# A change to a kernel

A Trainium2 kernel in raw Bass. Each change is traced through the code before it is run; then its result is given, and at the end why.

## The inputs

The reference program's inputs, by name, type and shape:

~~~text
x: float32 [8, 256, 512]
ctx_2048: float32 [8, 256, 512]
mask_BxS2_ff1: float32 [8, 256]
L0_xattn_Wq: float32 [512, 512]
L0_xattn_bq: float32 [512]
L0_xattn_Wk: float32 [512, 512]
L0_xattn_bk: float32 [512]
L0_xattn_Wv: float32 [512, 512]
L0_xattn_bv: float32 [512]
L0_xattn_Wqf: float32 [64, 32]
L0_xattn_Wkf: float32 [64, 32]
L0_xattn_Wo: float32 [512, 512]
L0_xattn_bo: float32 [512]
L0_ffn_w_gate: float32 [2048, 512]
L0_ffn_w_up: float32 [2048, 512]
L0_ffn_w_down: float32 [512, 2048]
L0_ffn_subln_weight: float32 [2048]
~~~

## The kernel

This version passes the check below.

~~~python
from contextlib import ExitStack
import numpy as np
import concourse.bass as bass
from concourse import mybir
from concourse.alu_op_type import AluOpType as ALU
ACT = mybir.ActivationFunctionType
F32 = mybir.dt.float32
F32R = mybir.dt.float32r
BF16 = mybir.dt.bfloat16
AX_X = mybir.AxisListType.X
RADD = bass.bass_isa.ReduceOp.add
P = 128
NB = 8
T = 256
H = 512
KC = H // P
NP = 8
FI = 2048
HF = FI // 2
VW = 66
VP = 68
NT = NB * T // P
WARM = 7
Y_ON_DVE = (26, 30)
YK_ON_DVE = (26, 30, 31)
HIGH_BANKS = (27, 29, 31)
HALVED = (14, 15)
TAIL = "D10 G12.0:a Q0123 K MG12.0:b,G12.1,D11 S0 S1 G13.0 G13.1 G14.0 G14.1 G15.0 G15.1 D12 D13 D14 D15"
MAGIC = 12582912.0
class Plan:
    def __init__(self):
        self.steps = []
        self.index = {}
    def add(self, lane, name, cost, waits, fn, dma=None):
        waits = [w for w in waits if w]
        for w in waits:
            assert w in self.index, (name, w)
        assert name not in self.index, name
        self.index[name] = len(self.steps)
        self.steps.append((lane, name, cost, waits, fn, dma))
        return name
    def queues(self):
        n = len(self.steps)
        users = [[] for _ in range(n)]
        missing = [0] * n
        due = [0.0] * n
        lanes = {}
        for i, (lane, _, _, waits, _, _) in enumerate(self.steps):
            lanes.setdefault(lane, []).append(i)
            ws = {self.index[w] for w in waits}
            missing[i] = len(ws)
            for w in ws:
                users[w].append(i)
        need = [1e9] * n
        t = 0.0
        for i in lanes["pe"]:
            need[i] = t
            t += self.steps[i][2]
        for i in reversed(range(n)):
            _, _, cost, _, _, dma = self.steps[i]
            for u in users[i]:
                need[i] = min(need[i], need[u] - cost - (0.1 if dma is None else 2.0))
        open_ = {lane: [i for i in q if not missing[i]] for lane, q in lanes.items()}
        head = 0
        free = {lane: 1.9 if lane == "act" else 0.0 for lane in lanes}
        out = {lane: [] for lane in lanes}
        moved = 0.0
        for _ in range(n):
            best = None
            for lane, q in open_.items():
                if lane == "pe":
                    if head < len(lanes["pe"]) and not missing[lanes["pe"][head]]:
                        i = lanes["pe"][head]
                    else:
                        continue
                elif q:
                    i = min(q, key=lambda j: (max(due[j], free[lane] + 0.2), need[j], j))
                else:
                    continue
                t = max(due[i], free[lane])
                if best is None or (t, i) < best[:2]:
                    best = (t, i, lane)
            t, i, lane = best
            if lane == "pe":
                head += 1
            else:
                open_[lane].remove(i)
            _, name, cost, _, _, dma = self.steps[i]
            out[lane].append(i)
            if dma is None:
                free[lane] = t + cost
                end = t + cost + 0.1
            else:
                free[lane] = t + 0.1
                moved = max(moved, t + 1.3) + cost
                end = moved + 1.2
            for u in users[i]:
                missing[u] -= 1
                due[u] = max(due[u], end)
                if not missing[u] and self.steps[u][0] != "pe":
                    open_[self.steps[u][0]].append(u)
        return out
    def emit(self, nc, block, sems, dma_sems):
        order = self.queues()
        wanted = {w for s in self.steps for w in s[3]}
        at = {}
        for lane, q in order.items():
            count = 0
            for i in q:
                _, name, _, _, _, dma = self.steps[i]
                if dma is None:
                    if name in wanted:
                        count += 1
                        at[name] = (sems[lane], count)
        issued = {}
        for lane, q in order.items():
            for i in q:
                _, name, _, _, _, dma = self.steps[i]
                if dma is not None:
                    issued[dma] = issued.get(dma, 0) + 16
                    at[name] = (dma_sems[dma], issued[dma])
        def run(lane, eng):
            seen = {}
            for i in order.get(lane, []):
                _, name, _, waits, fn, dma = self.steps[i]
                need = {}
                for w in waits:
                    s, v = at[w]
                    if need.get(s, (0, None))[0] < v:
                        need[s] = (v, w)
                for s, (v, _) in need.items():
                    if seen.get(s, 0) < v:
                        eng.wait_ge(s, v)
                        seen[s] = v
                last = fn(eng)
                if dma is not None:
                    last.then_inc(dma_sems[dma], 16)
                elif name in at:
                    last.then_inc(sems[lane], 1)
        block.tensor(lambda e: run("pe", e))
        block.scalar(lambda e: run("act", e))
        block.vector(lambda e: run("dve", e))
        block.gpsimd(lambda e: run("pool", e))
        def sync(e):
            run("sp", e)
            e.wait_ge(dma_sems["out"], issued["out"])
        block.sync(sync)
def xattn_bitffn_kernel(nc, x_d, ctx_d, wk_d, wv_d, wq_d, wo_d, feat_d, small_d, bv_d, bo_d, g_d, wg_d, wu_d, wd_d, out_d):
    pl = Plan()
    add = pl.add
    dma_names = ["xqT0", "xqT1", "xqT2", "yqT0", "yqT1", "yqT2", "yqT3"] + [f"yqH{i}.{hh}" for i in HALVED for hh in range(2)]
    with ExitStack() as es:
        def sb(name, shape, dt):
            return es.enter_context(nc.sbuf_tensor(name, shape, dt))
        ps = es.enter_context(nc.psum_tensor("ps", [P, 8, 512], F32))
        wqh = sb("wqh", [P, KC, H], F32R)
        wql = sb("wql", [P, KC, H], F32R)
        woh = sb("woh", [P, KC, H], F32R)
        wol = sb("wol", [P, KC, H], F32R)
        fth = sb("fth", [P, 384], F32R)
        ftl = sb("ftl", [P, 512], F32R)
        tern = [sb(n, [P, 4 * FI], BF16) for n in ("tg", "tu", "td")]
        kvc = sb("kvc", [P, NB, NP, 33], F32)
        g_b = sb("g_b", [P, FI], F32)
        bo_b = sb("bo_b", [P, H], F32)
        small = sb("small", [P, 152], F32)
        eye, bq, bk, mask = small[:, 0:128], small[:, 128:132], small[:, 132:136], small[:, 136:152]
        xs = sb("xs", [P, NT, H], F32)
        qoh = sb("qoh", [P, 1024], F32R)
        qol = sb("qol", [P, 1024], F32R)
        xn = sb("xn", [P, 2, H], F32)
        cm = sb("cm", [P, 2], F32)
        wsum = sb("wsum", [P, 12], F32)
        wst = sb("wst", [P, 16], F32)
        st = sb("st", [P, 2, NT, 6], F32)
        mv = sb("mv", [P, 2, NT, 2], F32)
        lnv = sb("lnv", [P, 2, NT], F32)
        rstd = sb("rstd", [P, 2, NT], F32)
        tk = sb("tk", [P, 18, NT], F32)
        dn = sb("dn", [P, 2, 16], F32)
        rd = sb("rd", [P, 2, 16], F32)
        AM, SXI, SX, SX3, CC, C2, S0, S1, SS, VE, RS, CRS, M0, M1, MX, SYI, SO, KK = range(18)
        sy = sb("sy", [P, NT], F32)
        top = es.enter_context(ExitStack())
        aph = top.enter_context(nc.sbuf_tensor("aph", [P, 2048], F32R))
        apl = top.enter_context(nc.sbuf_tensor("apl", [P, 2048], F32R))
        with ExitStack() as early:
            def sbk(name, shape, dt):
                return early.enter_context(nc.sbuf_tensor(name, shape, dt))
            craw = sbk("craw", [P, 2, KC * T], F32)
            wkh = sbk("wkh", [P, KC, H], F32R)
            wkl = sbk("wkl", [P, KC, H], F32R)
            kp = sbk("kp", [P, 2, 1024], F32)
            vt = sbk("vt", [P, 4, NP, VP], F32)
            fpd = sbk("fpd", [P, 256], F32R)
            bv_b = bo_b
            fraw = kp[:, 0, 0:640]
        def sbt(name, shape, dt):
            return top.enter_context(nc.sbuf_tensor(name, shape, dt))
        kvh = sbt("kvh", [P, NP, VW], F32R)
        kvl = sbt("kvl", [P, NP, VW], F32R)
        qy = sbt("qy", [P, 1024], F32R)
        rb = sbt("rb", [P, HF], F32)
        zb = sbt("zb", [P, 3, HF], F32)
        xq32 = sbt("xq32", [P, H], F32)
        xqb = sbt("xqb", [P, H], BF16)
        xqT = sbt("xqT", [P, 3, KC, P], BF16)
        yqb = sbt("yqb", [P, FI], BF16)
        yqT2 = sbt("yqT", [P, 2, 16, P], BF16)
        top.close()
        yqTe = sb("yqTe", [P, 2, 16, P], BF16)
        rbe = sb("rbe", [P, HF], F32)
        zbe = sb("zbe", [P, HF], F32)
        LATE = NT - 3
        zuser = {}
        for u in range(2 * NT):
            zuser[u] = u % 3 if u < 2 * NT - 6 else {26: 2, 27: 3, 28: 0, 29: 1, 30: 2, 31: 3}[u]
        def zbuf(u):
            z = zuser[u]
            before = [w for w in range(u) if zuser[w] == z]
            return zbe[:, :] if z == 3 else zb[:, z, :], before[-1] if before else None
        def yqT(i):
            return yqTe[:, i - LATE, :, :] if i in (LATE, LATE + 1) else yqT2[:, i % 2, :, :]
        def f32(ap):
            return ap.bitcast(F32)
        def dma(name, mb, waits, out, in_, sem):
            if sem not in dma_names:
                dma_names.append(sem)
            return add("sp", name, 2.9 * mb, waits, lambda e: e.dma_start(out, in_), sem)
        def mm(name, cost, waits, out, lhsT, rhs, start, stop):
            return add("pe", name, cost, waits, lambda e: e.matmul(out, lhsT, rhs, start=start, stop=stop))
        def act(name, cost, waits, out, in_, func, **kw):
            return add("act", name, cost, waits, lambda e: e.activation(out, in_, func, **kw))
        def tt(lane, name, cost, waits, out, a, b, op):
            return add(lane, name, cost, waits, lambda e: e.tensor_tensor(out, a, b, op))
        def ts(lane, name, cost, waits, out, a, s1, s2, op0, op1):
            return add(lane, name, cost, waits, lambda e: e.tensor_scalar(out, a, s1, s2, op0, op1))
        def stt(name, cost, waits, out, a, s, b, op0, op1):
            return add("dve", name, cost, waits, lambda e: e.scalar_tensor_tensor(out, a, s, b, op0, op1))
        def recip(name, cost, waits, out, a):
            return add("dve", name, cost, waits, lambda e: e.reciprocal(out, a))
        def products(tag, cost, waits, out, left, right, first=True, last=True):
            (lh, ll), (rh, rl) = left, right
            mm(tag + ".0", cost, waits, out, lh, rh, first, False)
            mm(tag + ".1", cost, [], out, lh, rl, False, False)
            return mm(tag + ".2", cost, [], out, ll, rh, False, last)
        add("pool", "cm0", 0.05, [], lambda e: e.memset(cm[:, 0:1], MAGIC))
        add("pool", "cm1", 0.05, [], lambda e: e.memset(cm[:, 1:2], -0.5))
        add("pool", "ones", 0.2, [], lambda e: e.memset(vt[:, :, :, 32:34], 1.0))
        slot = [xs[:, 4 * s:4 * s + 4, :].rearrange("p a b -> p (a b)") for s in range(4)]
        slot_user = [[], [], [], []]
        def load_slot(name, s, src):
            return dma(name, 1.0, slot_user[s], slot[s], src, f"slot{s}")
        def split(tag, s, n, hi, lo, loads, war=()):
            w = FI // n
            slot_user[s] = []
            for h in range(n):
                c = slice(w * h, w * h + w)
                waits = [loads[h % len(loads)], *war]
                hh = act(f"{tag}.hi{h}", 0.06 + w * 8.7e-4, waits, hi[:, c], slot[s][:, c], ACT.Copy)
                slot_user[s].append(tt("dve", f"{tag}.lo{h}", 0.07 + w * 1.04e-3, [hh] + waits, lo[:, c], slot[s][:, c], f32(hi[:, c]), ALU.subtract))
            return slot_user[s]
        def flat(t):
            return t[:, :, :].rearrange("p a b -> p (a b)")
        bank_user = {b: [] for b in range(8)}
        listed = []
        turn = [0]
        end1 = "at1.7.2"
        def ctx_load(b, n=1):
            w = KC * T // n
            for h in range(n):
                c = slice(w * h, w * h + w)
                dma(f"ctx{b}.in{h}", 0.5 / n, ctx_lo[b - 2] if b > 1 else [], craw[:, b % 2, c], ctx_d[b][:, c], f"ctx{b % 2}.{h}")
        def ctx_split(b, n=1):
            war = [f"v{b - 2}.1.3.2"] if b > 1 else []
            w = KC * T // n
            ctx_lo[b] = []
            for h in range(n):
                o = slice(w * h, w * h + w)
                c = slice(1024 * (b % 2) + w * h, 1024 * (b % 2) + w * h + w)
                act(f"ctx{b}.hi{h}", 0.06 + w * 8.7e-4, [f"ctx{b}.in{h}"] + war, aph[:, c], craw[:, b % 2, o], ACT.Copy)
                ctx_lo[b].append(tt("dve", f"ctx{b}.lo{h}", 0.07 + w * 1.04e-3, [f"ctx{b}.in{h}", f"ctx{b}.hi{h}"] + war, apl[:, c], craw[:, b % 2, o], f32(aph[:, c]), ALU.subtract))
        ctx_lo = {}
        cw = [slice(H * c, H * c + H) for c in range(KC)]
        def load_piece(c):
            dma(f"Wk.in{c}", 0.25, [], slot[0][:, cw[c]], wk_d[:, cw[c]], f"Wk{c}")
        def load_values(c):
            dma(f"Wv.in{c}", 0.25, [], slot[1][:, cw[c]], wv_d[:, cw[c]], f"Wv{c}")
        ctx_load(0, 4)
        for c in range(KC):
            load_piece(c)
        dma("small", 0.1, [], small[:, :], small_d, "small")
        dma("feat", 0.25, [], fraw, feat_d, "feat")
        for c in range(KC):
            load_values(c)
        dma("bv", 0.25, [], bv_b[:, :], bv_d, "bv")
        ctx_load(1)
        load_slot("Wq", 2, wq_d)
        ctx_split(0, 4)
        Wk_lo = split("Wk", 0, KC, flat(wkh), flat(wkl), [f"Wk.in{c}" for c in range(KC)])
        act("feat.hi", 0.52, ["feat"], fth[:, :], fraw[:, 0:384], ACT.Copy)
        act("fpad.hi", 0.4, ["feat"], fpd[:, :], fraw[:, 384:640], ACT.Copy)
        tt("dve", "fpad.lo", 0.4, ["fpad.hi"], ftl[:, 256:512], fraw[:, 384:640], f32(fpd[:, :]), ALU.subtract)
        tt("dve", "feat.lo", 0.4, ["feat.hi"], ftl[:, 0:256], fraw[:, 0:256], f32(fth[:, 0:256]), ALU.subtract)
        Wv_lo = split("Wv", 1, KC, flat(woh), flat(wol), [f"Wv.in{c}" for c in range(KC)])
        Wq_lo = split("Wq", 2, 2, flat(wqh), flat(wql), ["Wq"])
        dma("g", 1.0, [], g_b[:, :], g_d, "g")
        raw_d = [wg_d, wu_d, wd_d]
        chunk_slot = [3, 0, 1, 2]
        def ternary_load(w):
            for c in range(4):
                s = chunk_slot[c]
                ld = load_slot(f"w{w}.{c}", s, raw_d[w][:, c * 2048:c * 2048 + 2048])
                act(f"w{w}.{c}.abs", 1.85, [ld], tern[w][:, c * 2048:c * 2048 + 2048], slot[s], ACT.Abs, accum_out=wsum[:, 4 * w + c:4 * w + c + 1])
        def ternary(w):
            q = 4 * w
            add("dve", f"w{w}.sum", 0.07, [f"w{w}.{c}.abs" for c in range(4)],
                lambda e: e.tensor_reduce(wst[:, q:q + 1], wsum[:, q:q + 4], AX_X, ALU.add))
            add("pool", f"w{w}.all", 0.4, [f"w{w}.sum"],
                lambda e: e.partition_all_reduce(wst[:, q + 1:q + 2], wst[:, q:q + 1], P, RADD))
            ts("pool", f"w{w}.mean", 0.25, [f"w{w}.all"], wst[:, q + 2:q + 3], wst[:, q + 1:q + 2], 1.0 / (FI * H), 1e-5, ALU.mult, ALU.max)
            recip(f"w{w}.scale", 0.07, [f"w{w}.mean"], wst[:, q + 3:q + 4], wst[:, q + 2:q + 3])
            for c in range(4):
                s = chunk_slot[c]
                t = tern[w][:, c * 2048:c * 2048 + 2048]
                act(f"w{w}.{c}.fma", 1.95, [f"w{w}.scale", f"w{w}.{c}.abs", "cm0"], slot[s], slot[s], ACT.Identity, scale=wst[:, q + 3:q + 4], bias=cm[:, 0:1])
                ts("dve", f"w{w}.{c}.min", 1.13, [f"w{w}.{c}.fma"], t, slot[s], MAGIC, 1.0, ALU.subtract, ALU.min)
                slot_user[s] = [f"w{w}.{c}.min"]
                add("dve", f"w{w}.{c}.tern", 0.6, [f"w{w}.{c}.min"], lambda e, t=t: e.tensor_scalar(t, t, -1.0, None, ALU.max))
        Mg, Mu, Md = wst[:, 2:3], wst[:, 6:7], wst[:, 10:11]
        CW = wst[:, 12:13]
        def biased(tag, oqs, outs, k, bias, copy=None):
            for oq, src in zip(oqs, outs):
                act(f"{tag}.{oq}.hi", 0.4, [k, "small"], qoh[:, T * oq:T * oq + T], src, ACT.Identity, bias=bias[:, oq:oq + 1])
                if copy is not None:
                    act(f"{tag}.{oq}.copy", 0.4, [k, "small"], copy[:, T * oq:T * oq + T], src, ACT.Identity, bias=bias[:, oq:oq + 1])
            los = []
            copies = [f"{tag}.{oq}.copy" for oq in oqs] if copy is not None else []
            for oq, src in zip(oqs, outs):
                qs = slice(T * oq, T * oq + T)
                los.append(stt(f"{tag}.{oq}.lo", 0.4, [f"{tag}.{oqs[-1]}.hi", f"{tag}.{oq}.hi", k, "small"] + copies, qol[:, qs], src, bias[:, oq:oq + 1], f32(qoh[:, qs]), ALU.add, ALU.subtract))
            return los
        def keys(b):
            c0 = 1024 * (b % 2)
            first = b == 0
            banks = (0, 1, 2, 3) if first else (2, 2, 3, 3) if b % 2 else (0, 0, 1, 1)
            order = [(oq, kc) for kc in range(1, KC) for oq in range(4)] if first else [(oq, kc) for oq in range(4) for kc in range(KC)]
            outs = [ps[:, banks[oq], 256 * (0 if first else oq % 2):256 * (0 if first else oq % 2) + 256] for oq in range(4)]
            if first:
                for z, waits in enumerate((["ctx0.hi0", "Wk.hi0"], [ctx_lo[0][0]], [Wk_lo[0]])):
                    for oq in range(4):
                        ws = slice(P * oq, P * oq + P)
                        left, right = (wkl if z == 2 else wkh)[:, 0, ws], (apl if z == 1 else aph)[:, c0:c0 + T]
                        mm(f"kT0.{oq}.0.{z}", 0.1077, waits if oq == 0 else [], outs[oq], left, right, z == 0, False)
            for oq, kc in order:
                waits = [ctx_lo[b][kc * len(ctx_lo[b]) // KC], Wk_lo[kc]]
                if kc == 0 and oq % 2 == 0:
                    waits += bank_user[banks[oq]]
                ws = slice(P * oq, P * oq + P)
                cs = slice(c0 + T * kc, c0 + T * kc + T)
                k = products(f"kT{b}.{oq}.{kc}", 0.1077, waits, outs[oq], (wkh[:, kc, ws], wkl[:, kc, ws]), (aph[:, cs], apl[:, cs]), kc == 0, kc == KC - 1)
                if kc == KC - 1 and (first or oq % 2):
                    oqs = (oq,) if first else (oq - 1, oq)
                    bank_user[banks[oq]] = biased(f"kT{b}", oqs, [outs[z] for z in oqs], k, bk)
        def values(b, t):
            c0 = 1024 * (b % 2)
            out = ps[:, 4 + t, :]
            calls = []
            for kc in range(KC):
                cs = slice(c0 + T * kc + P * t, c0 + T * kc + P * t + P)
                for z in range(3):
                    def call(kc=kc, cs=cs, z=z):
                        waits = [Wv_lo[kc]] + ctx_lo[b] + (bank_user[4 + t] if kc == z == 0 else [])
                        left, right = apl if z == 2 else aph, wol if z == 1 else woh
                        last = kc == KC - 1 and z == 2
                        k = mm(f"v{b}.{t}.{kc}.{z}", 0.2138, waits, out, left[:, cs], right[:, kc, :], kc == z == 0, last)
                        if last:
                            dst = vt[:, (2 * b + t) % 4, :, :].rearrange("p a (c d) -> p a c d", c=2)[:, :, :, 0:32]
                            src = out.rearrange("p (a c d) -> p a c d", a=NP, c=2)
                            bvv = bv_b[:, :].rearrange("p (a c d) -> p a c d", a=NP, c=2)
                            bank_user[4 + t] = [tt("dve", f"v{b}.{t}.rows", 0.62, [k, "bv", "ones"], dst, src, bvv, ALU.add)]
                    calls.append(call)
            return calls
        def features(b):
            for t in range(2):
                for hf in range(2):
                    bank = (2 - 2 * t if b % 2 == 0 else 2 * t) + hf
                    for q in (2 * hf, 2 * hf + 1):
                        out = ps[:, bank, 256 * (q % 2):256 * (q % 2) + 256]
                        i = 2 * b + t
                        waits = [f"kT{b}.{q}.lo", "feat.lo"] + (bank_user[bank] if q % 2 == 0 else [])
                        qs = slice(T * q + P * t, T * q + P * t + P)
                        k = products(f"kf{i}.{q}", 0.1077, waits, out, (qoh[:, qs], qol[:, qs]), (fth[:, 0:256], ftl[:, 0:256]))
                    bank_user[bank] = [ts("dve", f"kf{i}.{hf}.rows", 0.66, [k, "small", "fpad.lo"], kp[:, t, 512 * hf:512 * hf + 512], ps[:, bank, :], 0.0, mask[:, i:i + 1], ALU.max, ALU.mult)]
        def kv(b):
            calls = []
            for half in range(2):
                for pr in range(4 * half, 4 * half + 4):
                    for t in range(2):
                        def call(half=half, pr=pr, t=t):
                            i = 2 * b + t
                            waits = [f"kf{i}.{half}.rows", f"v{b}.{t}.rows"] + (bank_user[6 + half] if pr % 4 == t == 0 else [])
                            out = ps[:, 6 + half, VW * (pr % 4):VW * (pr % 4) + VW]
                            k = mm(f"kv{b}.{pr}.{t}", 0.214, waits, out, kp[:, t, P * pr:P * pr + P], vt[:, i % 4, pr, 0:VW], t == 0, t == 1)
                            if pr % 4 == 3 and t == 1:
                                src = ps[:, 6 + half, 0:4 * VW].rearrange("p (c d) -> p c d", c=4)
                                for nm, r, c in (("even", 0, 0), ("odd", 64, 33)):
                                    act(f"kv{b}.{half}.{nm}", 0.3, [k], kvc[r:r + 64, b, 4 * half:4 * half + 4, :], src[r:r + 64, :, c:c + 33], ACT.Copy)
                                bank_user[6 + half] = [f"kv{b}.{half}.even", f"kv{b}.{half}.odd"]
                        calls.append(call)
            return calls
        Mg, Mu, Md = wst[:, 2:3], wst[:, 6:7], wst[:, 10:11]
        CW = wst[:, 12:13]
        def biased(tag, oqs, outs, k, bias, copy=None):
            for oq, src in zip(oqs, outs):
                act(f"{tag}.{oq}.hi", 0.4, [k, "small"], qoh[:, T * oq:T * oq + T], src, ACT.Identity, bias=bias[:, oq:oq + 1])
                if copy is not None:
                    act(f"{tag}.{oq}.copy", 0.4, [k, "small"], copy[:, T * oq:T * oq + T], src, ACT.Identity, bias=bias[:, oq:oq + 1])
            los = []
            copies = [f"{tag}.{oq}.copy" for oq in oqs] if copy is not None else []
            for oq, src in zip(oqs, outs):
                qs = slice(T * oq, T * oq + T)
                los.append(stt(f"{tag}.{oq}.lo", 0.4, [f"{tag}.{oqs[-1]}.hi", f"{tag}.{oq}.hi", k, "small"] + copies, qol[:, qs], src, bias[:, oq:oq + 1], f32(qoh[:, qs]), ALU.add, ALU.subtract))
            return los
        def bank():
            if listed:
                return listed.pop(0)
            turn[0] += 1
            return 4 + (turn[0] - 1) % 4
        def ln_stats(w, i, ready):
            add("dve", f"ln{w}.{i}.bst", 0.61, ready, lambda e: e.bn_stats(st[:, w, i, :], xs[:, i, :]))
            add("dve", f"ln{w}.{i}.agg", 0.08, [f"ln{w}.{i}.bst"], lambda e: e.bn_aggr(mv[:, w, i, :], st[:, w, i, :]))
            ts("pool", f"ln{w}.{i}.var", 0.25, [f"ln{w}.{i}.agg"], lnv[:, w, i:i + 1], mv[:, w, i, 1:2], 1.0, 1e-5, ALU.mult, ALU.add)
            return tt("pool", f"ln{w}.{i}.rstd", 0.47, [f"ln{w}.{i}.var", "cm1"], rstd[:, w, i:i + 1], lnv[:, w, i:i + 1], cm[:, 1:2], ALU.pow)
        def ln1(a):
            for t in range(2):
                i = 2 * a + t
                r = ln_stats(0, i, [f"x{a}"])
                war = [f"oT{i - 2}.3"] if a else [f"warm{WARM - 1}"]
                ts("dve", f"xn{i}", 0.34, [r, f"ln0.{i}.agg"] + war, xn[:, t, :], xs[:, i, :], mv[:, 0, i, 0:1], rstd[:, 0, i:i + 1], ALU.subtract, ALU.mult)
        def transposes(tag, t, waits):
            b = bank()
            for kc in range(KC):
                out, src = ps[:, b, P * kc:P * kc + P], xn[:, t, P * kc:P * kc + P]
                add("pe", f"{tag}.{kc}", 0.11, (waits + bank_user[b] + ["small"]) if kc == 0 else [], lambda e, out=out, src=src: e.transpose(out, src, eye))
            return b, f"{tag}.3"
        def s1(a, t):
            i = 2 * a + t
            b, k = transposes(f"xT{i}", t, [f"xn{i}"])
            src = ps[:, b, :].rearrange("p (a c) -> p a c", a=KC)
            def cols(z):
                return z[:, 0:1024].rearrange("p (a c) -> p a c", a=KC)[:, :, P * t:P * t + P]
            act(f"xT{i}.hi", 0.5, [k], cols(aph), src, ACT.Copy)
            bank_user[b] = [tt("dve", f"xT{i}.lo", 0.62, [k, f"xT{i}.hi"], cols(apl), src, f32(cols(aph)), ALU.subtract)]
        def s2(a, halves=range(2)):
            for o2 in halves:
                b = bank()
                for oq in (2 * o2, 2 * o2 + 1):
                    out = ps[:, b, 256 * (oq % 2):256 * (oq % 2) + 256]
                    ws = slice(P * oq, P * oq + P)
                    for kc in range(KC):
                        waits = []
                        if kc == 0:
                            waits = Wq_lo + [f"xT{2 * a}.lo", f"xT{2 * a + 1}.lo"] + (bank_user[b] if oq % 2 == 0 else [])
                        cs = slice(T * kc, T * kc + T)
                        k = products(f"qT{a}.{oq}.{kc}", 0.1077, waits, out, (wqh[:, kc, ws], wql[:, kc, ws]), (aph[:, cs], apl[:, cs]), kc == 0, kc == KC - 1)
                bank_user[b] = biased(f"qT{a}", (2 * o2, 2 * o2 + 1), [ps[:, b, 0:256], ps[:, b, 256:512]], k, bq, qy if a > 1 else None)
                if a > 1:
                    qs = slice(512 * o2, 512 * o2 + 512)
                    dma(f"qx{a}.{o2}", 0.125, bank_user[b], f32(qoh[64:128, qs]), f32(qol[0:64, qs]), f"qx{o2}")
                    dma(f"qy{a}.{o2}", 0.125, bank_user[b], f32(qy[0:64, qs]), f32(qol[64:128, qs]), f"qy{o2}")
        def features_of(a):
            return (flat(wkh), flat(wkl)) if a == 0 else (aph[:, :], apl[:, :])
        def s3(a, quads=range(4)):
            fh, fl = features_of(a)
            for q in quads:
                b = bank()
                for hf in range(2):
                    out = ps[:, b, 256 * hf:256 * hf + 256]
                    one = slice(P * hf, P * hf + P)
                    qs = slice(T * q, T * q + T)
                    war = bank_user[b] if hf == 0 else []
                    if a < 2:
                        k = products(f"qf{a}.{q}.{hf}", 0.1077, [f"qT{a}.{q}.lo"] + war, out, (fpd[:, one], ftl[:, 256 + P * hf:384 + P * hf]), (qoh[:, qs], qol[:, qs]))
                    else:
                        both = qy if hf else qoh
                        mm(f"qf{a}.{q}.{hf}.0", 0.1077, [f"qx{a}.{q // 2}", f"qy{a}.{q // 2}"] + war, out, fth[:, 256:384], both[:, qs], True, False)
                        k = mm(f"qf{a}.{q}.{hf}.1", 0.1077, [], out, ftl[:, 256 + P * hf:384 + P * hf], both[:, qs], False, True)
                cs = slice(512 * q, 512 * q + 512)
                act(f"qf{a}.{q}.hi", 0.5, [k], fh[:, cs], ps[:, b, :], ACT.Relu)
                bank_user[b] = [stt(f"qf{a}.{q}.lo", 0.62, [k, f"qf{a}.{q}.hi"], fl[:, cs], ps[:, b, :], 0.0, f32(fh[:, cs]), ALU.max, ALU.subtract)]
        def kv_blocks(a):
            war = [f"at{2 * a - 1}.7.2"] if a else []
            for nm, r, c in (("even", 0, 0), ("odd", 64, 33)):
                src = kvc[r:r + 64, a, :, :]
                hi, lo = kvh[r:r + 64, :, c:c + 33], kvl[r:r + 64, :, c:c + 33]
                act(f"kvh{a}.{nm}", 0.4, [f"kv{a}.0.{nm}", f"kv{a}.1.{nm}", "kvh0"] + war, hi, src, ACT.Copy)
                tt("dve", f"kvl{a}.{nm}", 0.35, [f"kvh{a}.{nm}", "kvl0"] + war, lo, src, f32(hi), ALU.subtract)
        def s4(a, t, cost=0.032):
            i = 2 * a + t
            calls = []
            for half in range(2):
                def first(half=half):
                    return bank()
                cell = {}
                for p4 in range(4):
                    pr = 4 * half + p4
                    cs = slice(T * pr + P * t, T * pr + P * t + P)
                    for z in range(3):
                        def call(half=half, pr=pr, p4=p4, z=z, cs=cs, cell=cell):
                            waits = []
                            if p4 == 0 and z == 0:
                                cell["b"] = bank()
                                waits = bank_user[cell["b"]] + [f"kvl{a}.even", f"kvl{a}.odd"]
                            if z == 0 and pr % 2 == 0:
                                waits = waits + [f"qf{a}.{pr // 2}.lo"]
                            b = cell["b"]
                            out = ps[:, b, VP * p4:VP * p4 + VW]
                            left = features_of(a)[z == 2]
                            right = kvl if z == 1 else kvh
                            mm(f"at{i}.{pr}.{z}", cost, waits, out, left[:, cs], right[:, pr, :], z == 0, z == 2)
                            if p4 == 3 and z == 2:
                                rows(half, b, f"at{i}.{pr}.{z}")
                        calls.append(call)
            def rows(half, b, k):
                src = ps[:, b, 0:4 * VP].rearrange("p (c d) -> p c d", c=4)
                d = slice(8 * half, 8 * half + 8)
                den = dn[:, t, d].rearrange("p (c d) -> p c d", c=4)
                add("dve", f"dn{i}.{half}", 0.08, [k], lambda e: e.tensor_scalar(den, src[:, :, 32:34], 1e-8, None, ALU.add))
                recip(f"rd{i}.{half}", 0.12, [f"dn{i}.{half}"], rd[:, t, d], dn[:, t, d])
                dst = xn[:, t, 256 * half:256 * half + 256].rearrange("p (c d e) -> p c d e", c=4, d=2)
                num = src.rearrange("p c (d e) -> p c d e", d=2)[:, :, :, 0:32]
                sc = rd[:, t, d].rearrange("p (c d) -> p c d", c=4).unsqueeze(3).broadcast_to((P, 4, 2, 32))
                bank_user[b] = [tt("dve", f"on{i}.{half}", 0.35, [k, f"rd{i}.{half}"], dst, num, sc, ALU.mult)]
            return calls
        def s5(a, t):
            i = 2 * a + t
            tt("pool", f"xbo{i}", 1.23, [f"xn{i}", "bo"], xs[:, i, :], xs[:, i, :], bo_b[:, :], ALU.add)
            b, k = transposes(f"oT{i}", t, [f"on{i}.0", f"on{i}.1"])
            cs = slice(512 * t, 512 * t + 512)
            act(f"oT{i}.hi", 0.5, [k], qoh[:, cs], ps[:, b, :], ACT.Copy)
            bank_user[b] = [tt("dve", f"oT{i}.lo", 0.62, [k, f"oT{i}.hi"], qol[:, cs], ps[:, b, :], f32(qoh[:, cs]), ALU.subtract)]
        def col(k, i):
            return tk[:, k, i:i + 1]
        def s6(a, t):
            i = 2 * a + t
            b = bank()
            for kc in range(KC):
                cs = slice(512 * t + P * kc, 512 * t + P * kc + P)
                waits = [f"oT{i}.lo"] + Wo_lo + bank_user[b] if kc == 0 else []
                k = products(f"pr{i}.{kc}", 0.2138, waits, ps[:, b, :], (qoh[:, cs], qol[:, cs]), (woh[:, kc, :], wol[:, kc, :]), kc == 0, kc == KC - 1)
            bank_user[b] = [tt("dve", f"x1.{i}", 0.62, [k, f"xbo{i}"], xs[:, i, :], ps[:, b, :], xs[:, i, :], ALU.add)]
            r = ln_stats(1, i, [f"x1.{i}"])
            war = [f"xq{i - 1}.b"] if i else [end1]
            ts("dve", f"xm{i}", 0.34, [r, f"ln1.{i}.agg"] + war, xq32[:, :], xs[:, i, :], mv[:, 1, i, 0:1], rstd[:, 1, i:i + 1], ALU.subtract, ALU.mult)
            add("dve", f"am{i}", 0.61, [f"xm{i}"], lambda e: e.tensor_reduce(col(AM, i), xq32[:, :], AX_X, ALU.max, apply_absolute_value=True))
            ts("pool", f"sxi{i}", 0.3, [f"am{i}"], col(SXI, i), col(AM, i), 1e-5, 1.0 / 127.0, ALU.max, ALU.mult)
            recip(f"sx{i}", 0.07, [f"sxi{i}"], col(SX, i), col(SXI, i))
            act(f"xq{i}.m", 0.7, [f"sx{i}", f"am{i}", f"xm{i}", "cm0"], xq32[:, :], xq32[:, :], ACT.Identity, scale=col(SX, i), bias=cm[:, 0:1])
            war = [f"xqT{i - 1}"] if i else [end1]
            add("dve", f"xq{i}.b", 0.34, [f"xq{i}.m"] + war, lambda e: e.tensor_scalar(xqb[:, :], xq32[:, :], MAGIC, None, ALU.subtract))
            war = [f"U{i - 3}.1"] if i > 2 else [end1]
            add("sp", f"xqT{i}", 0.4, [f"xq{i}.b"] + war, lambda e: e.dma_start_transpose(xqT[:, i % 3, :, :], xqb[:, :]), f"xqT{i % 3}")
            ts("pool", f"sx3{i}", 0.35, [f"sxi{i}"], col(SX3, i), col(SXI, i), col(SXI, i), col(SXI, i), ALU.mult, ALU.mult)
            tt("pool", f"cc{i}", 0.15, [f"sx3{i}", "CW"], col(CC, i), col(SX3, i), CW, ALU.mult)
            ts("pool", f"c2{i}", 0.25, [f"cc{i}"], col(C2, i), col(CC, i), col(CC, i), 1.0 / FI, ALU.mult, ALU.mult)
        def gate_up(i, h):
            calls = []
            base = 4 if 2 * i + h in HIGH_BANKS else 0
            for w, nm, b0 in ((0, "G", base), (1, "U", base + 2)):
                for kc in range(KC):
                    for n in range(2):
                        def call(w=w, nm=nm, b0=b0, kc=kc, n=n):
                            waits = []
                            if kc == 0 and n == 0:
                                waits = bank_user[b0] + bank_user[b0 + 1] + [f"xqT{i}"] + [f"w{w}.{c}.tern" for c in range(4)]
                            o = FI * kc + HF * h + 512 * n
                            last = kc == KC - 1 and n == 1
                            name = f"{nm}{i}.{h}" if last else f"{nm}{i}.{h}.{kc}.{n}"
                            mm(name, 0.2138, waits, ps[:, b0 + n, :], xqT[:, i % 3, kc, :], tern[w][:, o:o + 512], kc == 0, kc == KC - 1)
                            if last:
                                gate_rows() if nm == "G" else up_rows()
                        calls.append(call)
            u = 2 * i + h
            zs, z_before = zbuf(u)
            two = u >= 2 * NT - 6
            r_ = rbe if two and u % 2 else rb
            r_war = f"at{NT - 1}.7.2" if u == 2 * NT - 5 else f"zz{u - (2 if u > 2 * NT - 6 else 1)}" if u else end1
            def gate_rows():
                g = ps[:, base:base + 2, :].rearrange("p a b -> p (a b)")
                act(f"R{u}", 0.95, [f"G{i}.{h}", r_war], r_[:, :], g, ACT.Relu)
                bank_user[base] = bank_user[base + 1] = [f"R{u}"]
                act(f"RR{u}", 0.97, [f"R{u}"], r_[:, :], r_[:, :], ACT.Square)
            def up_rows():
                war = [f"yb{z_before}"] if z_before is not None else [end1, f"at{NT - 1}.7.2"] if u == 27 else [end1]
                bank_user[base + 2] = bank_user[base + 3] = [tt("dve", f"Z{u}", 1.15, [f"U{i}.{h}", f"RR{u}"] + war, zs, ps[:, base + 2:base + 4, :].rearrange("p a b -> p (a b)"), r_[:, :], ALU.mult)]
                quick = u in Y_ON_DVE
                act(f"zz{u}", 1.07, [f"Z{u}"], r_[:, :], zs, ACT.Square, accum_out=col(S0 + h, i))
                tt("dve" if quick else "pool", f"Y{u}", 1.15 if quick else 2.3, [f"Z{u}", f"zz{u}", "g"], zs, zs, g_b[:, HF * h:HF * h + HF], ALU.mult)
                add("dve", f"ym{u}", 1.15, [f"Y{u}"], lambda e: e.tensor_reduce(col(M0 + h, i), zs, AX_X, ALU.max, apply_absolute_value=True))
                if h:
                    quantize()
            def quantize():
                tt("pool", f"ss{i}", 0.15, [f"zz{u - 1}", f"zz{u}"], col(SS, i), col(S0, i), col(S1, i), ALU.add)
                ts("pool", f"ve{i}", 0.25, [f"ss{i}", f"c2{i}"], col(VE, i), col(SS, i), col(C2, i), 1e-6, ALU.mult, ALU.add)
                tt("pool", f"rs{i}", 0.47, [f"ve{i}", "cm1"], col(RS, i), col(VE, i), cm[:, 1:2], ALU.pow)
                tt("pool", f"crs{i}", 0.15, [f"rs{i}", f"cc{i}"], col(CRS, i), col(RS, i), col(CC, i), ALU.mult)
                ts("pool", f"mx{i}", 0.35, [f"ym{u - 1}", f"ym{u}", f"crs{i}"], col(MX, i), col(M0, i), col(M1, i), col(CRS, i), ALU.max, ALU.mult)
                ts("pool", f"syi{i}", 0.3, [f"mx{i}"], col(SYI, i), col(MX, i), 1e-5, 1.0 / 127.0, ALU.max, ALU.mult)
                recip(f"sy{i}", 0.07, [f"syi{i}"], sy[:, i:i + 1], col(SYI, i))
                tt("dve" if i >= NT - 3 else "pool", f"kk{i}", 0.1, [f"sy{i}", f"crs{i}"], col(KK, i), sy[:, i:i + 1], col(CRS, i), ALU.mult)
                tt("pool", f"so{i}", 0.15, [f"syi{i}", "w2.mean"], col(SO, i), col(SYI, i), Md, ALU.mult)
                for hh in range(2):
                    v = 2 * i + hh
                    z = zbuf(v)[0]
                    ready = [f"kk{i}", f"ym{v}", f"Y{v}", "cm0"]
                    if v in YK_ON_DVE:
                        ts("dve", f"yk{v}", 0.72, ready, z, z, col(KK, i), cm[:, 0:1], ALU.mult, ALU.add)
                    else:
                        act(f"yk{v}", 1.13, ready, z, z, ACT.Identity, scale=col(KK, i), bias=cm[:, 0:1])
                    war = [f"yqT{i - 1}.{hh}" if i - 1 in HALVED else f"yqT{i - 1}"] if i else [end1]
                    dst = yqb[:, HF * hh:HF * hh + HF]
                    add("dve", f"yb{v}", 0.6, [f"yk{v}"] + war, lambda e, dst=dst, z=z: e.tensor_scalar(dst, z, MAGIC, None, ALU.subtract))
                war = [f"at{NT - 1}.7.2"] if i in (LATE, LATE + 1) else [f"D{i - (4 if i > LATE else 2)}.15"] if i > 1 else [end1]
                if i in HALVED:
                    for hh in range(2):
                        add("sp", f"yqT{i}.{hh}", 0.9, [f"yb{2 * i + hh}"] + war,
                            lambda e, hh=hh: e.dma_start_transpose(yqT(i)[:, 8 * hh:8 * hh + 8, :], yqb[:, HF * hh:HF * hh + HF]), f"yqH{i}.{hh}")
                else:
                    add("sp", f"yqT{i}", 1.8, [f"yb{2 * i}", f"yb{2 * i + 1}"] + war, lambda e: e.dma_start_transpose(yqT(i), yqb[:, :]), f"yqT{i % 4}")
            return calls
        def down(i):
            calls = []
            cell = {}
            n = 2 if i == NT - 1 else 1
            w = H // n
            for j, c in [(j, c) for js in (range(0, 8), range(8, 16)) for c in range(n) for j in js]:
                def call(j=j, c=c):
                    waits = []
                    if j == 0:
                        cell[c] = bank()
                        waits = [f"yqT{i}.0" if i in HALVED else f"yqT{i}"] + [f"w2.{z}.tern" for z in range(4)] + bank_user[cell[c]]
                    if j == 8 and i in HALVED:
                        waits = [f"yqT{i}.1"]
                    b = cell[c]
                    k = mm(f"D{i}.{j}" if c == n - 1 else f"D{i}.{j}.{c}", 0.2138 / n, waits, ps[:, b, 0:w], yqT(i)[:, j, :], tern[2][:, 512 * j + w * c:512 * j + w * c + w], j == 0, j == 15)
                    if j == 15:
                        cs = slice(w * c, w * c + w)
                        tag = f"{i}" if n == 1 else f"{i}.{c}"
                        bank_user[b] = [stt(f"y{tag}", 0.7 / n, [k, f"so{i}", f"ln1.{i}.bst", f"xm{i}"], xs[:, i, cs], ps[:, b, 0:w], col(SO, i), xs[:, i, cs], ALU.mult, ALU.add)]
                        dma(f"out{tag}", 0.25 / n, [f"y{tag}"], out_d[i // 2, :, i % 2, cs], xs[:, i, cs], "out")
                calls.append(call)
            return calls
        def mix(main, side, lag=0, end=0):
            side = list(side)
            left, room = len(side), len(main) - lag - end
            for n, call in enumerate(main):
                call()
                k = n - lag + 1
                while side and k > 0 and left - len(side) < (left * k + room - 1) // room:
                    side.pop(0)()
            for call in side:
                call()
        zeros = xn[:, 0, 0:320].bitcast(BF16)
        add("dve", "zeros", 0.3, [], lambda e: e.memset(xn[:, 0, 0:320], 0.0))
        for n in range(WARM):
            mm(f"warm{n}", 0.427, ["zeros"], ps[:, 7, :], zeros[:, 0:128], zeros[:, 128:640], True, True)
        ternary_load(0)
        last = NB - 1
        for b in range(NB):
            keys(b)
            if b == last:
                break
            if b:
                mix(kv(b - 1), [])
            if b >= 1:
                ctx_load(b + 1)
            else:
                ctx_split(1)
            mix(values(b, 0) + values(b, 1), [])
            if b >= 1:
                ctx_split(b + 1)
            features(b)
            if b in (0, 2, 4):
                ternary(b // 2)
                if b < 4:
                    ternary_load(b // 2 + 1)
            if b == 4:
                ts("pool", "CW", 0.3, ["w0.mean", "w1.mean"], CW, Mg, Mg, Mu, ALU.mult, ALU.mult)
                load_slot("Wo", 3, wo_d)
                for n in range(6):
                    dma(f"x{n}", 0.5, slot_user[n // 2], xs[:, 2 * n:2 * n + 2, :], x_d[n], f"x{n}")
            if b == 5:
                ln1(0)
        add("pool", "kvh0", 0.5, ctx_lo[last], lambda e: e.memset(f32(kvh[:, :, :]), 0.0))
        add("pool", "kvl0", 0.5, ctx_lo[last], lambda e: e.memset(f32(kvl[:, :, :]), 0.0))
        listed += [4, 5, 0, 1]
        mix(kv(last - 1), [])
        s1(0, 0)
        s1(0, 1)
        kv_blocks(0)
        features(last)
        s2(0)
        listed += [2, 3, 0, 1]
        s3(0, (0, 1))
        main = values(last, 0) + values(last, 1)
        mix(main[:6], [])
        s3(0, (2, 3))
        listed += [2, 3, 0, 1]
        mix(main[6:], s4(0, 0, 0.1) + s4(0, 1, 0.1), 4)
        left = kv(last)
        mix(left[:8], [])
        dma("bo", 0.25, [f"v{last}.0.rows", f"v{last}.1.rows"], bo_b[:, :], bo_d, "bo")
        Wo_lo = split("Wo", 3, 2, flat(woh), flat(wol), ["Wo"], [f"v{last}.1.3.2"])
        for n in range(6, NB):
            dma(f"x{n}", 0.5, slot_user[n // 2], xs[:, 2 * n:2 * n + 2, :], x_d[n], f"x{n}")
        listed += [4, 5, 6, 7, 4, 5, 6, 7]
        s5(0, 0)
        s5(0, 1)
        mix(left[8:], [])
        ln1(1)
        s6(0, 0)
        s1(1, 0)
        s1(1, 1)
        s6(0, 1)
        s2(1)
        kv_blocks(1)
        for p in range(NB - 2):
            a, n = p + 1, p + 2
            early = (0, 1) if p == 0 else ()
            s3(a, early)
            mix(gate_up(2 * p, 0), [])
            s3(a, [q for q in range(4) if q not in early])
            if p:
                kv_blocks(a)
            side = s4(a, 0) + s4(a, 1)
            side.insert(36, lambda: s5(a, 0))
            main = gate_up(2 * p, 1) + (down(2 * p - 1) if p else []) + gate_up(2 * p + 1, 0) + gate_up(2 * p + 1, 1)
            mix(main, side, 6, 10)
            s5(a, 1)
            ln1(n)
            s6(a, 0)
            s1(n, 0)
            s1(n, 1)
            s6(a, 1)
            s2(n)
            if n < NB - 1:
                mix(down(2 * p), [])
        a = NB - 1
        rest = {}
        def part(word):
            word, _, z = word.partition(":")
            if z != "b":
                rest[word] = gate_up(int(word[1:3]), int(word[4])) if word[0] == "G" else down(int(word[1:]))
            return rest[word][:8] if z == "a" else rest[word][8:] if z == "b" else rest[word]
        for word in TAIL.split():
            c, r = word[0], word[1:]
            if c == "Q":
                s3(a, [int(q) for q in r])
            elif c == "K":
                kv_blocks(a)
            elif c == "M":
                side = s4(a, 0) + s4(a, 1)
                side.insert(36, lambda: s5(a, 0))
                mix(sum([part(w) for w in r.split(",")], []), side, 6, 10)
                s5(a, 1)
            elif c == "S":
                s6(a, int(r))
            else:
                mix(part(word), [])
        sems = {lane: es.enter_context(nc.semaphore(f"s_{lane}")) for lane in ("pe", "act", "dve", "pool", "sp")}
        dma_sems = {n: es.enter_context(nc.semaphore(f"q_{n}")) for n in dma_names}
        with nc.Block() as block:
            pl.emit(nc, block, sems, dma_sems)
_INS = ["x", "ctx", "wk", "wv", "wq", "wo", "feat", "small", "bv", "bo", "g", "wg", "wu", "wd"]
def kernel(**inputs):
    import numpy as _np
    import concourse.bacc as _bacc
    from concourse import mybir as _mybir
    from concourse.bass_utils import run_bass_kernel_spmd as _run
    a = {k: _np.asarray(v) for k, v in inputs.items()}
    def rows(w, k):
        return w.T.reshape(k, P, -1).transpose(1, 0, 2).reshape(P, -1)
    def wide(v):
        return _np.broadcast_to(v, (P, v.size))
    def cols(v):
        return v.reshape(-1, P).T
    feat = _np.zeros((P, 640), _np.float32)
    for h in range(4):
        feat[32 * h:32 * h + 32, 64 * h:64 * h + 64] = a["L0_xattn_Wkf"].T
        for c in (256, 384 + 128 * (h // 2)):
            feat[32 * h:32 * h + 32, c + 64 * (h % 2):c + 64 * (h % 2) + 64] = a["L0_xattn_Wqf"].T
    small = _np.concatenate([_np.eye(P, dtype=_np.float32), cols(a["L0_xattn_bq"]), cols(a["L0_xattn_bk"]), cols(a["mask_BxS2_ff1"].reshape(-1))], 1)
    laid = {
        "x": a["x"].reshape(NB, 2, P, H).transpose(0, 2, 1, 3),
        "ctx": a["ctx_2048"].reshape(NB, T, KC, P).transpose(0, 3, 2, 1).reshape(NB, P, KC * T),
        "wk": rows(a["L0_xattn_Wk"], KC), "wv": rows(a["L0_xattn_Wv"], KC),
        "wq": rows(a["L0_xattn_Wq"], KC), "wo": rows(a["L0_xattn_Wo"], KC),
        "feat": feat, "small": small,
        "bv": wide(a["L0_xattn_bv"]), "bo": wide(a["L0_xattn_bo"]), "g": wide(a["L0_ffn_subln_weight"]),
        "wg": rows(a["L0_ffn_w_gate"], KC), "wu": rows(a["L0_ffn_w_up"], KC), "wd": rows(a["L0_ffn_w_down"], 16),
    }
    nc = _bacc.Bacc("TRN2", target_bir_lowering=False, num_devices=1)
    arrays, args = {}, []
    for name in _INS:
        v = _np.ascontiguousarray(laid[name])
        arrays[f"in_{name}_dram"] = v
        args.append(nc.dram_tensor(f"in_{name}_dram", v.shape, _mybir.dt.from_np(v.dtype), kind="ExternalInput").ap())
    args.append(nc.dram_tensor("out_0_dram", (NB, P, 2, H), _mybir.dt.float32, kind="ExternalOutput").ap())
    xattn_bitffn_kernel(nc, *args)
    r = _run(nc, [arrays], core_ids=[0])
    return r.results[0]["out_0_dram"].reshape(NB, P, 2, H).transpose(0, 2, 1, 3).reshape(NB, T, H)
~~~

## The check

Each version is built for the chip and then run in the instruction-level simulator with its race detector on. The run must end, and the outputs must be finite and agree with the reference within bounds. A version can fail by a data race, a semaphore race, a deadlock, NaN or inf, wrong values, a read of memory that it has not written, or a refusal by the build. The simulator fills memory that was never written with NaN and refuses most reads of bytes that still belong to an earlier tile.

## Change 1, to the kernel above

~~~diff
--- before.py
+++ after.py
@@ -153,22 +153,8 @@
         def sb(name, shape, dt):
             return es.enter_context(nc.sbuf_tensor(name, shape, dt))
         ps = es.enter_context(nc.psum_tensor("ps", [P, 8, 512], F32))
-        wqh = sb("wqh", [P, KC, H], F32R)
-        wql = sb("wql", [P, KC, H], F32R)
-        woh = sb("woh", [P, KC, H], F32R)
-        wol = sb("wol", [P, KC, H], F32R)
-        fth = sb("fth", [P, 384], F32R)
-        ftl = sb("ftl", [P, 512], F32R)
-        tern = [sb(n, [P, 4 * FI], BF16) for n in ("tg", "tu", "td")]
-        kvc = sb("kvc", [P, NB, NP, 33], F32)
-        g_b = sb("g_b", [P, FI], F32)
-        bo_b = sb("bo_b", [P, H], F32)
         small = sb("small", [P, 152], F32)
         eye, bq, bk, mask = small[:, 0:128], small[:, 128:132], small[:, 132:136], small[:, 136:152]
-        xs = sb("xs", [P, NT, H], F32)
-        qoh = sb("qoh", [P, 1024], F32R)
-        qol = sb("qol", [P, 1024], F32R)
-        xn = sb("xn", [P, 2, H], F32)
         cm = sb("cm", [P, 2], F32)
         wsum = sb("wsum", [P, 12], F32)
         wst = sb("wst", [P, 16], F32)
@@ -179,8 +165,22 @@
         tk = sb("tk", [P, 18, NT], F32)
         dn = sb("dn", [P, 2, 16], F32)
         rd = sb("rd", [P, 2, 16], F32)
+        sy = sb("sy", [P, NT], F32)
+        kvc = sb("kvc", [P, NB, NP, 33], F32)
+        wqh = es.enter_context(nc.sbuf_tensor("wqh", [P, KC, H], F32R, align_bytes=512))
+        wql = sb("wql", [P, KC, H], F32R)
+        woh = sb("woh", [P, KC, H], F32R)
+        wol = sb("wol", [P, KC, H], F32R)
+        fth = sb("fth", [P, 384], F32R)
+        ftl = sb("ftl", [P, 512], F32R)
+        tern = [sb(n, [P, 4 * FI], BF16) for n in ("tg", "tu", "td")]
+        g_b = sb("g_b", [P, FI], F32)
+        bo_b = sb("bo_b", [P, H], F32)
+        xs = sb("xs", [P, NT, H], F32)
+        qoh = sb("qoh", [P, 1024], F32R)
+        qol = sb("qol", [P, 1024], F32R)
+        xn = sb("xn", [P, 2, H], F32)
         AM, SXI, SX, SX3, CC, C2, S0, S1, SS, VE, RS, CRS, M0, M1, MX, SYI, SO, KK = range(18)
-        sy = sb("sy", [P, NT], F32)
         top = es.enter_context(ExitStack())
         aph = top.enter_context(nc.sbuf_tensor("aph", [P, 2048], F32R))
         apl = top.enter_context(nc.sbuf_tensor("apl", [P, 2048], F32R))
@@ -197,8 +197,6 @@
             fraw = kp[:, 0, 0:640]
         def sbt(name, shape, dt):
             return top.enter_context(nc.sbuf_tensor(name, shape, dt))
-        kvh = sbt("kvh", [P, NP, VW], F32R)
-        kvl = sbt("kvl", [P, NP, VW], F32R)
         qy = sbt("qy", [P, 1024], F32R)
         rb = sbt("rb", [P, HF], F32)
         zb = sbt("zb", [P, 3, HF], F32)
@@ -207,6 +205,8 @@
         xqT = sbt("xqT", [P, 3, KC, P], BF16)
         yqb = sbt("yqb", [P, FI], BF16)
         yqT2 = sbt("yqT", [P, 2, 16, P], BF16)
+        kvh = sbt("kvh", [P, NP, VW], F32R)
+        kvl = sbt("kvl", [P, NP, VW], F32R)
         top.close()
         yqTe = sb("yqTe", [P, 2, 16, P], BF16)
         rbe = sb("rbe", [P, HF], F32)
~~~

### Trace

1. Hunks in order.
 - Hunk 1 removes the large buffers, `kvc` and `xn` from the head of the allocations, so `small` comes first.
 - Hunk 2 puts `sy`, `kvc`, then the large buffers after `rd`, with `wqh` at `align_bytes=512`.
 - Hunk 3 removes `kvh`, `kvl` from the front of the `sbt` group.
 - Hunk 4 adds them after `yqT2`. No instruction, wait or semaphore changes.

2. Does it still fit? Bytes per partition:
 - small group through `rd`: 3416; `sy` 64; `kvc` 8448, together 11928.
 - four weights 32768, `fth`/`ftl` 3584, `tern` 49152, `g_b` 8192, `bo_b` 2048, `xs` 32768, `qoh`/`qol`/`xn` 12288, giving 152728.
 - `aph`+`apl` 16384, then the `sbt` group 43136: total 212248.

 The Trainium skill's SBUF page gives about 208 KiB usable. Slack is about 600. Rounding of `cm` and `wsum` to 32 bytes would add 40, and the 512 alignment adds at most 511. The sum stays under the limit. The later `yqTe`, `rbe`, `zbe` total 16384 and lie exactly on `aph`/`apl`, as before.

3. The `early` stack closes before any `sbt`, so the `sbt` group reuses its bytes. Offsets after `apl`: `craw` 0–8192, `wkh` 8192–16384, `wkl` 16384–24576, `kp` 24576–32768, `vt` 32768–41472, `fpd` 41472–42496.

4. The old `sbt` group had `kvh` 0–2112 and `kvl` 2112–4224, both inside `craw`. Their first writers are `add("pool", "kvh0", 0.5, ctx_lo[last], ...)` and `kvl0`, waiting on `ctx_lo[7]`, the last readers of `craw`. Those waits suit that overlay.

5. New offsets: `qy` 0–4096, `rb` 4096–8192, `zb` 8192–20480, `xq32` 20480–22528, `xqb` 22528–23552, `xqT` 23552–26624, `yqb` 26624–30720, `yqT2` 30720–38912, `kvh` 38912–41024, `kvl` 41024–43136. One `vt` slot is 8·68·4 = 2176 bytes, so slot 2 is 37120–39296 and slot 3 is 39296–41472. `kvh` therefore lies on slots 2 and 3. `kvl` lies on the end of slot 3 and on all of `fpd`.

6. Is the old use of `vt` finished when `kvh0` runs? Odd `b` uses slots `(2*b+t)%4` = 2 and 3. For b=5, `kv5.*` reads them on PE, planned after `keys(6)`. `ctx7.hi0` and `ctx7.lo0` wait on `ctx7.in0` and `v5.1.3.2`, which precedes `keys(6)` on PE. Thus neither `kvh0` nor `kvl0` has a wait on `kv5`. The memset on Pool can write slots 2 and 3 while the PE still has `kv5` to read.

7. Could chance order on ACT or DVE supply that edge for b=5? Possibly, since the queues are chosen greedily, so b=7 is checked too. `v7.0.rows` and `v7.1.rows` write slots 2 and 3 on DVE, after `values(7)`. `kvh0.even` writes `kvh` on ACT, waiting only on `kv0.*`, `kvh0` and no `war` for a=0. In the same period `at0.*` reads `kvh`, waiting on `kvl0.even`, `kvl0.odd`, `qf0.*` and banks, but not on `v7.0.rows`. The `rows` write therefore lands on bytes being read as `kvh`, with no edge. After it, `kv7.*` reads those bytes as values, and `at` matmuls read them as the kv block. Both contents cannot be live together, so no added wait repairs this while `at0` stands before `kv7` on PE.

8. `fpd`: `s3(0)` and `s3(1)` use `fpd[:, one]` as lhsT, waiting on `qT{a}.{q}.lo`. `kvl0` zeroes these bytes after `ctx_lo[7]` only, and nothing rewrites `fpd`. If `kvl0` is ordered first the features are spoiled; if nothing orders the two accesses, they race. Either way it is a fault.

9. The other moved buffers. `qy` over `craw` is first written for a=2, far behind `ctx7.lo`. `rb`, `zb` over `wkh`/`wkl` wait `end1` = `at1.7.2`, the last reader of `features_of(0)`. `xq32` onward follow `pr0`, which sits behind `left[8:]` of `kv(last)` on PE, so `kp` and `vt` are read out. These close. `kvc` and `wqh` only change address in live memory.

10. Weighing: the operands remain legal and the space closes. The faults are the unordered memset against `kv5`/`fpd` and the `v7.*.rows` write against `kvh` use. A race detector should meet one of these accesses before any output is compared. The forecast is a data race.

Verdict before the run: it fails with a data race (chance of passing: 2 in 100).

### Result

The version failed with a data race.

~~~text
RaceCondition: Single-core race (core 0)
READ(vt) without proper synchronization with prior op WRITE(kvh) which is Pool instruction #25, but this READ is only synchronized with Pool instructions through #20.
Prior Instruction I-5440 :  PL Memset wait:S[s_dve]>=113 out=[dt.float32@kvh_set:[[528, 128], [1, 528]]] mode=Const constant=0  update:S[s_pool]++1
Current Instruction I-829 :  PE Matmult wait:S[s_dve]>=111 out=[dt.float32@ps_set+3072:[[4096, 128], [1, 66]]] in=[dt.float32@vt_set+1632:[[2176, 128], [1, 66]], dt.float32@kp_set+1024:[[2048, 128], [1, 128]]] start_tensor_calc=False stop_tensor_calc=True tile_size=(128, 128) tile_position=(0, 0) 
~~~

## Trying a fix

Step 6 found this: Pool's `kvh` memset (waiting `s_dve` 113) meets PE's `vt` read. Element 1632 is slot 3, `pr` 0, byte 39296, inside `kvh`; `kp_set+1024` gives `t` 1, likely `kv5`. The read waits only for `s_dve` 111, Pool 20.

~~~diff
--- before.py
+++ after.py
@@ -198,4 +198,6 @@
         def sbt(name, shape, dt):
             return top.enter_context(nc.sbuf_tensor(name, shape, dt))
+        kvh = sbt("kvh", [P, NP, VW], F32R)
+        kvl = sbt("kvl", [P, NP, VW], F32R)
         qy = sbt("qy", [P, 1024], F32R)
         rb = sbt("rb", [P, HF], F32)
@@ -206,6 +208,4 @@
         yqb = sbt("yqb", [P, FI], BF16)
         yqT2 = sbt("yqT", [P, 2, 16, P], BF16)
-        kvh = sbt("kvh", [P, NP, VW], F32R)
-        kvl = sbt("kvl", [P, NP, VW], F32R)
         top.close()
         yqTe = sb("yqTe", [P, 2, 16, P], BF16)
~~~

`kvh` and `kvl` return to bytes 0–4224 over `craw`, whose last readers are the `ctx_lo[7]` steps that both memsets wait for; `vt` and `fpd` are then clear of them. Every later offset in the `sbt` group is again that of the passing kernel. The regrouped small buffers, `kvc` and the 512-byte alignment stay, within the same 212248-byte total plus rounding. The remaining risk is a dependence on absolute addresses, which is small. Chance of passing: 96 in 100.

The patched version passed the check.

The run confirms that moving `kvh` and `kvl` cures the fault; the patched version was not run on a chip. It gives up hunks 3 and 4 and keeps the first two; the moves of `kvh` and `kvl` were tested together. No wait is added. One slip: the read does not wait for "Pool 20", which is how far the race report finds it synchronised. The read is that of `kv5` for certain, not only likely: slot 3 belongs to odd `b`, `kv1` and `kv3` stand before `v5.1.3.2` on PE, for which the `ctx7` steps wait, and `kv7` stands after `at0`, whose waits lead back to the memset.

## Why change 1 failed

When bytes pass to another tensor, its first write must be ordered, directly or through other waits, after every use of the old one. The rule follows from the message and the semaphores of `emit`. Before the change, `ctx_lo[last]` guarded the memsets because they lay on `craw`. The Trainium skill's page "Trainium Architecture — The Big Picture" has engines synchronise only through semaphores, so on a chip the memset could likewise zero values still to be multiplied.

The trace in hindsight. Steps 5 and 6 decided it and hold. The message settles the doubt that step 7 opens with: chance queue order did not supply the edge.

Step 9 is false in "`rb`, `zb` over `wkh`/`wkl`": `rb` at 4096–8192 lies in `craw`, and of the two only `zb` lies over the weights. The `end1` wait still closes it.

Step 4 holds for `craw` as a whole, but its reason is loose for single bytes: half 0 (0–4096), which holds all of `kvh` and most of `kvl` in the kernel before the change, is last read by `ctx6`. `ctx7` reads only half 1, where the last 128 bytes of `kvl` lie.

The `v7` rows and `fpd` faults of steps 7 and 8 are real in the code, but the run stopped before showing them. The patched version has neither, since `kvh` and `kvl` there reach only byte 4224.

To carry over. When allocations that reuse closed tensors' bytes are reordered, recompute each offset and check that the first writer's waits cover, directly or through other waits, the last reads and writes of every tensor now underneath, including tensors still being rewritten.
